# Attention softmax: moving the row-max subtraction from the Vector engine into PSUM, with the exponential read straight from the score banks

A Trainium2 kernel in raw Bass, reviewed for correctness before it was run.

## The reference

~~~python
import numpy as np
import jax
import jax.numpy as jnp
def _softmax(x, axis=-1):
    return jax.nn.softmax(x, axis=axis)
def _gelu(x):
    return jax.nn.gelu(x, approximate=True)
def _silu(x):
    return jax.nn.silu(x)
def _sigmoid(x):
    return jax.nn.sigmoid(x)
def _layernorm(x, axis=-1, eps=1e-05):
    m = jnp.mean(x, axis=axis, keepdims=True)
    v = jnp.var(x, axis=axis, keepdims=True)
    return (x - m) / jnp.sqrt(v + eps)
def _scatter_add(tgt, idx, src, axis=0):
    return tgt.at[idx].add(src)
def _segment_sum(src, seg, n):
    return jax.ops.segment_sum(src, seg, n)
kernel_name = 'mk_adaln_ffn_d2_seqx_r8_8e9ffb'
def setup_inputs(seed: int=0):
    np.random.seed(seed)
    _w = jnp.asarray
    def _rec_inputs():
        import jax
        import jax.numpy as jnp
        _rk = jax.random.key(seed)
        x = -0.0002071 + 1 * jax.random.normal(jax.random.fold_in(_rk, 1), (128, 32, 128), jnp.float32)
        _lenS = 32 - jax.random.randint(jax.random.fold_in(_rk, 7), (128,), 0, max(1, 32 // 4) + 1, jnp.int32)
        _lenS2 = 32 - jax.random.randint(jax.random.fold_in(_rk, 8), (128,), 0, max(1, 32 // 4) + 1, jnp.int32)
        cond_8 = jax.random.uniform(jax.random.fold_in(_rk, 11), (128, 8), jnp.float32, 0.0, 0.983423)
        return (x, cond_8)
    x, cond_8 = _rec_inputs()
    def _L0_cond_setup():
        import jax, jax.numpy as jnp
        import numpy as np
        R = 16
        ALPHA = 32.0
        SCALING = ALPHA / R
        key = jax.random.key(seed)
        ks = jax.random.split(key, 6)
        B, T, C, O, E = (16, 1500, 128, 128, 8)
        x = jax.random.normal(ks[0], (B, T, C), dtype=jnp.float32)
        w = jax.random.uniform(ks[1], (B, E), dtype=jnp.float32)
        W_base = jax.random.normal(ks[2], (O, C), dtype=jnp.float32) * 0.02
        b_base = jax.random.normal(ks[3], (O,), dtype=jnp.float32) * 0.02
        As = jax.random.normal(ks[4], (E, R, C), dtype=jnp.float32) * 0.02
        Bs = jax.random.normal(ks[5], (E, O, R), dtype=jnp.float32) * 0.02
        return {'x': x, 'w': w, 'W_base': W_base, 'b_base': b_base, 'As': As, 'Bs': Bs}
    _L0_cond_all = _L0_cond_setup()
    _L0_cond_in = {k: v for k, v in _L0_cond_all.items() if k in ('W_base', 'b_base', 'As', 'Bs')}
    del _L0_cond_all
    def _L0_ffn_setup():
        import jax, jax.numpy as jnp
        import numpy as np
        FEATURES = 128
        D_IN = 128
        def fp8_gemm_optimized(x, input_scale, kernel, kernel_scale):
            s_in = input_scale[0]
            s_k = kernel_scale[0]
            x_q = (x.astype(jnp.float32) / s_in).astype(jnp.float8_e4m3fn)
            k_q = (kernel.astype(jnp.float32) / s_k).astype(jnp.float8_e4m3fn)
            y = jnp.dot(x_q.astype(jnp.float32), k_q.astype(jnp.float32), preferred_element_type=jnp.float32)
            return y * (s_in * s_k)
        key = jax.random.key(seed)
        kx, kk, kb = jax.random.split(key, 3)
        x = jax.random.normal(kx, (4, 1024, D_IN), dtype=jnp.float32)
        limit = np.sqrt(6.0 / (D_IN + FEATURES)).astype(np.float32)
        kernel = jax.random.uniform(kk, (D_IN, FEATURES), dtype=jnp.float32, minval=-limit, maxval=limit).astype(jnp.bfloat16)
        input_scale = jnp.ones((1,), dtype=jnp.float32)
        kernel_scale = jnp.ones((1,), dtype=jnp.float32)
        bias = jnp.zeros((FEATURES,), dtype=jnp.bfloat16)
        return {'x': x, 'kernel': kernel, 'input_scale': input_scale, 'kernel_scale': kernel_scale, 'bias': bias}
    _L0_ffn_all = _L0_ffn_setup()
    _L0_ffn_in = {k: v for k, v in _L0_ffn_all.items() if k in ('kernel', 'input_scale', 'kernel_scale', 'bias')}
    del _L0_ffn_all
    def _L1_cond_setup():
        import jax, jax.numpy as jnp
        import numpy as np
        key = jax.random.key(seed)
        k1, k2, k3, k4, k5 = jax.random.split(key, 5)
        B, N, T, O, G = (32, 32, 128, 128, 8)
        x = jax.random.normal(k1, (B, N, T), dtype=jnp.float32)
        y = jax.random.uniform(k2, (B, G), dtype=jnp.float32)
        weight = jax.random.normal(k3, (G, O, T), dtype=jnp.float32) * (1.0 / np.sqrt(T))
        mask = jax.random.uniform(k4, (O, T), dtype=jnp.float32)
        bias = jax.random.normal(k5, (O,), dtype=jnp.float32)
        return {'x': x, 'y': y, 'weight': weight, 'mask': mask, 'bias': bias}
    _L1_cond_all = _L1_cond_setup()
    _L1_cond_in = {k: v for k, v in _L1_cond_all.items() if k in ('weight', 'mask', 'bias')}
    del _L1_cond_all
    def _L1_ffn_setup():
        import jax, jax.numpy as jnp
        import numpy as np
        B, S, H, NH, E, F = (4, 128, 128, 16, 8, 512)
        D = H // NH
        EPS = 1e-05
        def _layernorm(x, g, b):
            mu = jnp.mean(x, axis=-1, keepdims=True)
            var = jnp.var(x, axis=-1, keepdims=True)
            return (x - mu) * jax.lax.rsqrt(var + EPS) * g + b
        key = jax.random.key(seed)
        ks = jax.random.split(key, 16)
        s = 0.02
        return {'x': jax.random.normal(ks[0], (B, S, H), jnp.float32), 'ln1_g': jnp.ones((H,), jnp.float32), 'ln1_b': jnp.zeros((H,), jnp.float32), 'ln2_g': jnp.ones((H,), jnp.float32), 'ln2_b': jnp.zeros((H,), jnp.float32), 'wq': jax.random.normal(ks[1], (H, H), jnp.float32) * s, 'bq': jnp.zeros((H,), jnp.float32), 'wk': jax.random.normal(ks[2], (H, H), jnp.float32) * s, 'bk': jnp.zeros((H,), jnp.float32), 'wv': jax.random.normal(ks[3], (H, H), jnp.float32) * s, 'bv': jnp.zeros((H,), jnp.float32), 'wo': jax.random.normal(ks[4], (H, H), jnp.float32) * s, 'bo': jnp.zeros((H,), jnp.float32), 'gate_w': jax.random.normal(ks[5], (H, E), jnp.float32) * s, 'gate_b': jnp.zeros((E,), jnp.float32), 'w1': jax.random.normal(ks[6], (E, H, F), jnp.float32) * s, 'b1': jnp.zeros((E, F), jnp.float32), 'w2': jax.random.normal(ks[7], (E, F, H), jnp.float32) * s, 'b2': jnp.zeros((E, H), jnp.float32)}
    _L1_ffn_all = _L1_ffn_setup()
    _L1_ffn_in = {k: v for k, v in _L1_ffn_all.items() if k in ('ln1_g', 'ln1_b', 'ln2_g', 'ln2_b', 'wq', 'bq', 'wk', 'bk', 'wv', 'bv', 'wo', 'bo', 'gate_w', 'gate_b', 'w1', 'b1', 'w2', 'b2')}
    del _L1_ffn_all
    return {'x': x, 'cond_8': cond_8, 'L0_cond_W_base': _L0_cond_in['W_base'], 'L0_cond_b_base': _L0_cond_in['b_base'], 'L0_cond_As': _L0_cond_in['As'], 'L0_cond_Bs': _L0_cond_in['Bs'], 'L0_ffn_kernel': _L0_ffn_in['kernel'], 'L0_ffn_input_scale': _L0_ffn_in['input_scale'], 'L0_ffn_kernel_scale': _L0_ffn_in['kernel_scale'], 'L0_ffn_bias': _L0_ffn_in['bias'], 'L1_cond_weight': _L1_cond_in['weight'], 'L1_cond_mask': _L1_cond_in['mask'], 'L1_cond_bias': _L1_cond_in['bias'], 'L1_ffn_ln1_g': _L1_ffn_in['ln1_g'], 'L1_ffn_ln1_b': _L1_ffn_in['ln1_b'], 'L1_ffn_ln2_g': _L1_ffn_in['ln2_g'], 'L1_ffn_ln2_b': _L1_ffn_in['ln2_b'], 'L1_ffn_wq': _L1_ffn_in['wq'], 'L1_ffn_bq': _L1_ffn_in['bq'], 'L1_ffn_wk': _L1_ffn_in['wk'], 'L1_ffn_bk': _L1_ffn_in['bk'], 'L1_ffn_wv': _L1_ffn_in['wv'], 'L1_ffn_bv': _L1_ffn_in['bv'], 'L1_ffn_wo': _L1_ffn_in['wo'], 'L1_ffn_bo': _L1_ffn_in['bo'], 'L1_ffn_gate_w': _L1_ffn_in['gate_w'], 'L1_ffn_gate_b': _L1_ffn_in['gate_b'], 'L1_ffn_w1': _L1_ffn_in['w1'], 'L1_ffn_b1': _L1_ffn_in['b1'], 'L1_ffn_w2': _L1_ffn_in['w2'], 'L1_ffn_b2': _L1_ffn_in['b2']}
def reference(x, cond_8, L0_cond_W_base, L0_cond_b_base, L0_cond_As, L0_cond_Bs, L0_ffn_kernel, L0_ffn_input_scale, L0_ffn_kernel_scale, L0_ffn_bias, L1_cond_weight, L1_cond_mask, L1_cond_bias, L1_ffn_ln1_g, L1_ffn_ln1_b, L1_ffn_ln2_g, L1_ffn_ln2_b, L1_ffn_wq, L1_ffn_bq, L1_ffn_wk, L1_ffn_bk, L1_ffn_wv, L1_ffn_bv, L1_ffn_wo, L1_ffn_bo, L1_ffn_gate_w, L1_ffn_gate_b, L1_ffn_w1, L1_ffn_b1, L1_ffn_w2, L1_ffn_b2):
    import jax
    import jax.numpy as jnp
    def _L0_cond_ref(x, w, W_base, b_base, As, Bs):
        import jax, jax.numpy as jnp
        import numpy as np
        R = 16
        ALPHA = 32.0
        SCALING = ALPHA / R
        out = jnp.einsum('btc,oc->bto', x, W_base) + b_base
        h = jnp.einsum('btc,erc->bter', x, As)
        lora = jnp.einsum('bter,eor,be->bto', h, Bs, w)
        return out + lora * SCALING
    def _L0_ffn_ref(x, kernel, input_scale, kernel_scale, bias):
        import jax, jax.numpy as jnp
        import numpy as np
        FEATURES = 128
        D_IN = 128
        def fp8_gemm_optimized(x, input_scale, kernel, kernel_scale):
            s_in = input_scale[0]
            s_k = kernel_scale[0]
            x_q = (x.astype(jnp.float32) / s_in).astype(jnp.float8_e4m3fn)
            k_q = (kernel.astype(jnp.float32) / s_k).astype(jnp.float8_e4m3fn)
            y = jnp.dot(x_q.astype(jnp.float32), k_q.astype(jnp.float32), preferred_element_type=jnp.float32)
            return y * (s_in * s_k)
        dtype = jnp.bfloat16
        x = x.astype(dtype)
        orig_shape = x.shape
        x2 = x.reshape(-1, x.shape[-1])
        y = fp8_gemm_optimized(x2, input_scale, kernel, kernel_scale)
        y = y.astype(dtype) + bias
        return y.reshape(orig_shape[:-1] + (FEATURES,))
    def _L1_cond_ref(x, y, weight, mask, bias):
        import jax, jax.numpy as jnp
        import numpy as np
        masked_w = weight * mask[None, :, :]
        w_bot = jnp.einsum('bg,got->bot', y, masked_w)
        return jnp.einsum('bnt,bot->bno', x, w_bot) + bias
    def _L1_ffn_ref(x, ln1_g, ln1_b, ln2_g, ln2_b, wq, bq, wk, bk, wv, bv, wo, bo, gate_w, gate_b, w1, b1, w2, b2):
        import jax, jax.numpy as jnp
        import numpy as np
        B, S, H, NH, E, F = (4, 128, 128, 16, 8, 512)
        D = H // NH
        EPS = 1e-05
        def _layernorm(x, g, b):
            mu = jnp.mean(x, axis=-1, keepdims=True)
            var = jnp.var(x, axis=-1, keepdims=True)
            return (x - mu) * jax.lax.rsqrt(var + EPS) * g + b
        b, s, h = x.shape
        hn = _layernorm(x, ln1_g, ln1_b)
        q = (hn @ wq + bq).reshape(b, s, NH, D).transpose(0, 2, 1, 3)
        k = (hn @ wk + bk).reshape(b, s, NH, D).transpose(0, 2, 1, 3)
        v = (hn @ wv + bv).reshape(b, s, NH, D).transpose(0, 2, 1, 3)
        scores = jnp.einsum('bhqd,bhkd->bhqk', q, k) / jnp.sqrt(jnp.float32(D))
        attn = jax.nn.softmax(scores, axis=-1)
        o = jnp.einsum('bhqk,bhkd->bhqd', attn, v)
        o = o.transpose(0, 2, 1, 3).reshape(b, s, h)
        x = x + (o @ wo + bo)
        hn2 = _layernorm(x, ln2_g, ln2_b).reshape(-1, h)
        logits = hn2 @ gate_w + gate_b
        idx = jnp.argmax(logits, axis=-1)
        mid = jax.nn.relu(jnp.einsum('th,ehf->etf', hn2, w1) + b1[:, None, :])
        y = jnp.einsum('etf,efh->eth', mid, w2) + b2[:, None, :]
        moe = y[idx, jnp.arange(hn2.shape[0])]
        return x + moe.reshape(b, s, h)
    x = x + _L0_ffn_ref(_L0_cond_ref(x, cond_8, L0_cond_W_base, L0_cond_b_base, L0_cond_As, L0_cond_Bs), L0_ffn_kernel, L0_ffn_input_scale, L0_ffn_kernel_scale, L0_ffn_bias)
    x = x + _L1_ffn_ref(_L1_cond_ref(x, cond_8, L1_cond_weight, L1_cond_mask, L1_cond_bias), L1_ffn_ln1_g, L1_ffn_ln1_b, L1_ffn_ln2_g, L1_ffn_ln2_b, L1_ffn_wq, L1_ffn_bq, L1_ffn_wk, L1_ffn_bk, L1_ffn_wv, L1_ffn_bv, L1_ffn_wo, L1_ffn_bo, L1_ffn_gate_w, L1_ffn_gate_b, L1_ffn_w1, L1_ffn_b1, L1_ffn_w2, L1_ffn_b2)
    return x
_drawn_inputs = setup_inputs
def setup_inputs(seed=0):
    import zlib
    import numpy as np
    out = dict(_drawn_inputs(seed))
    spreads = {'L0_ffn_bias': (0.0, 0.1),
     'L1_ffn_ln1_g': (1.0, 0.6),
     'L1_ffn_ln1_b': (0.0, 0.8),
     'L1_ffn_ln2_g': (1.0, 0.2),
     'L1_ffn_ln2_b': (0.0, 0.291),
     'L1_ffn_bq': (0.0, 0.8),
     'L1_ffn_bk': (0.0, 0.8),
     'L1_ffn_bv': (0.0, 0.427),
     'L1_ffn_bo': (0.0, 0.1),
     'L1_ffn_gate_b': (0.0, 0.1),
     'L1_ffn_b1': (0.0, 0.438),
     'L1_ffn_b2': (0.0, 0.1)}
    factors = {'L1_ffn_wq': 8.0, 'L1_ffn_wk': 8.0}
    for name, (base, spread) in spreads.items():
        noise = np.random.default_rng([zlib.crc32(name.encode()), seed]).standard_normal(out[name].shape)
        drawn = base * np.exp(spread * noise) if base else spread * noise
        out[name] = jnp.asarray(drawn.astype(out[name].dtype))
    for name, factor in factors.items():
        out[name] = (out[name] * factor).astype(out[name].dtype)
    return out
~~~

## The kernel before

This version passed the check below.

Parts that the change does not touch are left out, as marked.

~~~python
from contextlib import ExitStack
import numpy as np
import concourse.bass as bass
from concourse import mybir
F32 = mybir.dt.float32
BF16 = mybir.dt.bfloat16
U32 = mybir.dt.uint32
ALU = mybir.AluOpType
ACT = mybir.ActivationFunctionType
AX = mybir.AxisListType
P = 128
B, S, H = 128, 32, 128
N_TOK = B * S
G = 8
R = 16
LORA_SCALE = 2.0
NH, D = 16, 8
E, F = 8, 512
EPS = 1e-5
CHUNK = 512
NC = N_TOK // CHUNK
CB = CHUNK // S
NG = CHUNK // P
GB = P // S
HQ = 4
NI = H // 32
FB = F // P
ROW = 2 * H + 1
REGION = N_TOK + P
NT = (N_TOK + E * (P - 1)) // P
SNAP = 6
# ... lines 32 to 34 left out
NEARLY = 2
PAD_ID = 65536.0
FP8_MAX_IN = 464.0
F32_MAX = 3.4028234e38
MIX_BANK = (1, 2, 1, 3)
FIRST_STEPS, FIRST_PAIR = 20, 15
SECOND_STEPS, SECOND_PAIR = 20, 15
SETUP_STEPS = 13
W1_WIDTH = F + FB + H
PACK = [
    [("lora_a", H), ("w_base", H), ("lora_b", H), ("lora_w", B), ("b_base", 1), ("s_in", 1), ("s_k", 1)],
    [("mask_o", 16), ("y_rep", B), ("mix_w", G * H), ("mix_mask", G * H)],
    [("ident", P), ("wq", H), ("wk", H), ("wv", H), ("wo", H), ("gate_w", E), ("ln1_g", 1), ("ln1_b", 1),
     ("ln2_g", 1), ("ln2_b", 1), ("bq", 1), ("bk", 1), ("mask_h", HQ), ("mix_bias", H), ("bv", 1), ("bo", H),
     ("gate_b", E), ("upper", P), ("ids", N_TOK // P), ("region", E), ("rank8", E), ("tile_no", 1),
     ("tile_at", 1), ("expert_no", E), ("octal", 4 * NF2)],
    [("w2", E * F)],
]
WIDTH = [sum(w for _, w in part) for part in PACK]
def build(nc, x_t, packs, w1, kernel8, bias8, out):
    ctx = ExitStack()
    with ctx:
        def sb(name, shape, dt=F32):
            return ctx.enter_context(nc.sbuf_tensor(name, shape, dt))
        names = """in0 in1 in2 in3 in8 consts mix_masked setup setup2 bias8_out bias_mm x_in0 x_in1
            h_mm hs u_mm u_out uv uvs pow2 guard gv q8 y_mm y_out yb2 x1 ybd wb_mm wb_out
            z_mm x1_tr x1_tok z ln1 rstd1 nmr1 hn hn_tr hn_t qkv_mm q_out kx_out v_out zb
            s_mm smax ssub sexp st sums rsum recip rcx pv_mm rt_mm diag0 diag o_t
            wo_mm xp ln2 rstd2 nmr2 hn2 resid tr2 hn2_t gate_mm pick rank_mm ids slot scattered
            sched1 sched2 pads rows_in0 rows_in1 rows_in2 rows_in3 w1_in0 w1_in1 w1_in2 w1_in3 t_tr t_xt mid_mm relu_a relu_v out_mm
            tiles_tr1 tiles_tr2 res fin stored0 stored1 stored2 stored3 held_pe held_dve held_pool""".split()
        sem = {n: ctx.enter_context(nc.semaphore(n)) for n in names}
        def wait(eng, name, value):
            if isinstance(value, int) and value <= 0:
                return
            eng.wait_ge(sem[name], value)
        def wait_turn(eng, name, s, u, turns):
            wait(eng, f"{name}{u}", (16 // turns) * (s - u) + 16)
        def hold(eng, name):
            eng.sem_inc(sem[name], 1)
        pk = [sb(f"pack{n}_sb", [P, w]) for n, w in enumerate(WIDTH)]
        col = {}
        for n, part in enumerate(PACK):
            at = 0
            for name, w in part:
                col[name] = pk[n][:, at:at + w]
# ... lines 81 to 90 left out
        s_out = sb("s_out", [P, 1])
        bk_mask = sb("bk_mask", [P, HQ])
        minus_half = sb("minus_half", [P, NG])
        ones_b = sb("ones_b", [P, P], BF16)
# ... lines 95 to 169 left out
        so = ctx.enter_context(nc.psum_tensor("so", [P, 4, 512], F32))
        dn = [ctx.enter_context(nc.psum_tensor(f"d{n}", [P, 512], F32)) for n in range(4)]
        routed = nc.dram_tensor("routed", [(E + 1) * REGION, ROW], F32).ap()
# ... lines 173 to 194 left out
        def setup_k8_dve(dve):
# ... lines 196 to 210 left out
            dve.wait_ge(done, 12)
            dve.tensor_tensor(k8[:, :], k8f[:, :], k8_magic[:, :], ALU.subtract).then_inc(done, 1)
            dve.wait_ge(done, 13)
        def setup2_dve(dve):
# ... lines 215 to 272 left out
        def moe_pe(pe):
            expert = expert_words(pe)
            def turn(s):
                wait_turn(pe, "rows_in", s, s % 4, 4)
                if s == 0:
                    wait(pe, "o_t", NC - 1)
                if s == NEARLY:
                    wait(pe, "o_t", NC)
                wait(pe, "t_xt", before(s) + 1)
                pe.transpose(bank_turn(s), rin[s % 4][:, 0:H], col["ident"]).then_inc(sem["t_tr"], 1)
            def hidden(s):
                wait_turn(pe, "w1_in", s, s % 4, 4)
# ... lines 285 to 288 left out
                if s == NEARLY:
                    wait(pe, "o_t", NC)
                wait(pe, "t_xt", s + 1)
                wait(pe, "relu_a", 3 * (before(s) + 1))
# ... lines 293 to 321 left out
        def moe_act(act):
            def normed(s):
                wait(act, "t_tr", s + 1)
                wait(act, "mid_mm", s - 1)
                act.activation(xt[s % 2][:, :], bank_turn(s), ACT.Identity, bias=col["ln2_b"],
                               scale=col["ln2_g"]).then_inc(sem["t_xt"], 1)
            def relu(s):
                wait(act, "mid_mm", s + 1)
# ... lines 330 to 339 left out
        def tables_dve(dve):
# ... lines 341 to 343 left out
            def linker(name):
                count = [0]
                def link(ins, ends=True):
                    count[0] += 1
                    ins.then_inc(sem[name], 1)
# ... lines 349 to 410 left out
        def moe_dve(dve):
            def relu(s):
                wait(dve, "mid_mm", s + 1)
                wait(dve, "out_mm", s - 1)
                dve.tensor_scalar(mid[s % 2][:, 3, :], bank_mid(s, 3), w1s[s % 4][:, F + 3:F + 4], 0.0,
                                  ALU.add, ALU.max).then_inc(sem["relu_v"], 1)
            def finish(s):
                u = s % 4
# ... lines 419 to 427 left out
        def moe_pool(pool):
# ... lines 429 to 438 left out
            def store(s):
# ... lines 440 to 443 left out
                pool.indirect_dma_start(out, bass.IndirectOffsetOnAxis(id_u[u][:, 0:1], 0), ob[u][:, :], None,
                                        bounds_check=N_TOK - 1, oob_is_err=False).then_inc(sem[f"stored{u}"], 16)
            def step(s):
                if not ends(s):
# ... lines 448 to 465 left out
        def _(sp):
# ... lines 467 to 469 left out
            def iteration(a, n, j, m, p):
                if a is not None:
                    wait(sp, "x1", a - 1)
                    sp.dma_start(xb[:, p, :], x_t[:, bass.ds(a * CHUNK, CHUNK)]).then_inc(sem[f"x_in{p}"], 16)
                if isinstance(a, int) and a < 3:
                    sp.dma_start(pk[a + 1][:, :], packs[a + 1]).then_inc(sem[f"in{a + 1}"], 16)
            run(sp, iteration)
# ... lines 477 to 480 left out
        def _(pe):
            turn, hidden, output, step = moe_pe(pe)
            def late(m):
                return isinstance(m, int) and m >= NC - 2
            def mix(a, k):
                for u in range(2):
                    blk = 2 * k + u
                    mm = pe.matmul(dn[MIX_BANK[k]][:, u * 256:(u + 1) * 256], col["mix_w"][:, blk * P:(blk + 1) * P],
                                   ybd[:, :, :].rearrange("p o b -> p (o b)"), start=True, stop=True)
                mm.then_inc(sem["wb_mm"], 1)
            def scores(blocks):
                for i in blocks:
                    f = slice(32 * i, 32 * i + 32)
                    for g in range(NG):
                        for b in range(GB):
                            mm = pe.matmul(so[32 * b:32 * b + 32, i, g * P:(g + 1) * P],
                                           qt[f, (g * GB + b) * S:(g * GB + b + 1) * S],
                                           kx[f, g * GB + b, :, :].rearrange("p h s -> p (h s)"),
                                           start=True, stop=True, tile_position=(32 * i, 32 * b))
                    mm.then_inc(sem["s_mm"], 1)
            def values(groups_of):
                for g in groups_of:
                    for b in range(GB):
                        f = slice(32 * b, 32 * b + 32)
                        for i in range(NI):
                            mm = pe.matmul(so[32 * i:32 * i + 32, b, g * P:(g + 1) * P],
                                           v[f, g, 32 * i:32 * i + 32], pt[f, i, g * P:(g + 1) * P],
                                           start=True, stop=True, tile_position=(32 * b, 32 * i))
                return mm
            def iteration(a, n, j, m, p):
                q = 1 - p
                if a is not None:
                    wait_turn(pe, "x_in", a, p, 2)
                    wait(pe, "q_out", a - 1)
                    pe.matmul(dn[0][:, :], col["lora_a"], xb[:, p, :], start=True, stop=True).then_inc(sem["h_mm"], 1)
                    wait(pe, "y_out", a)
                    pe.matmul(dn[2][:, :], col["w_base"], xb[:, p, :], start=True, stop=False)
                    wait(pe, "hs", a + 1)
                    pe.matmul(dn[2][:, :], col["lora_b"], hs[:, :], start=False, stop=True).then_inc(sem["u_mm"], 1)
                if isinstance(a, int) and a == 0:
                    pe.wait_ge(sem["setup2"], 1)
                    pe.matmul(dn[3][:, 0:H], bv_b[:, :], col["wo"], start=True, stop=True).then_inc(sem["bias_mm"], 1)
                if m is not None:
                    wait(pe, "o_t", m + 1)
                    wait(pe, "v_out", m + 2 if not isinstance(m, int) else min(m + 2, NC))
                    wait(pe, "hn2_t", m)
                    if isinstance(m, int) and m == NC - 1:
                        wait(pe, "slot", 5 * m)
                    for g in range(NG):
                        mm = pe.matmul(dn[3][:, g * P:(g + 1) * P], o_t[:, g, :, :].rearrange("p b s -> p (b s)"),
                                       col["wo"], start=True, stop=True)
                    mm.then_inc(sem["wo_mm"], 1)
                if j is not None:
                    wait(pe, "o_t", j)
                    wait(pe, "q_out", j + 1)
                    wait(pe, "kx_out", HQ * (j + 1))
                    hold(pe, "held_pe")
                    scores(range(0, 2))
                if late(m) and m == NC - 2:
                    wait(pe, "hn_t", NC)
                    wait(pe, "y_out", NC)
                    wait(pe, "sched1", FIRST_PAIR)
                    pairs_pe(pe, dn[2], "tiles_tr1")
                if late(m) and m == NC - 1:
                    turn(2)
                    output(1)
                    hidden(2)
                    turn(3)
                    step(2)
                    step(3)
                if a is not None:
                    wait(pe, "ybd", a + 1)
                    wait(pe, "wb_out", 4 * a)
                    if m is not None:
                        wait(pe, "o_t", m + 1)
                    pe.wait_ge(sem["mix_masked"], 1)
                    mix(a, 0)
                if n is not None:
                    wait(pe, "x1", n + 1)
                    wait(pe, "wb_out", 4 * (n + 1))
                    wait(pe, "hs", a + 1 if a is not None else NC)
                    wait(pe, "q_out", n)
                    for g in range(NG):
                        for b in range(GB):
                            c = g * GB + b
                            mm = pe.matmul(dn[0][32 * b:32 * b + 32, g * P:(g + 1) * P],
                                           x1[:, q, c * S:(c + 1) * S], wb[:, c, :], start=True, stop=True)
                    mm.then_inc(sem["z_mm"], 1)
                if j is not None:
                    scores(range(2, 3))
                if m is not None:
                    wait(pe, "hn2", NG * (m + 1))
                    wait(pe, "xp", m + 1)
                    for g in range(NG):
                        mm = pe.transpose(dn[3][:, g * P:(g + 1) * P], rows[:, g, 0:H], col["ident"])
                    mm.then_inc(sem["tr2"], 1)
                if j is not None:
                    scores(range(3, NI))
                if late(m) and m == NC - 2:
                    turn(0)
                if a is not None:
                    wait(pe, "u_out", a + 1)
                    mix(a, 1)
                    wait(pe, "wb_out", 4 * a + 1)
                    mix(a, 2)
                    if m is not None:
                        wait(pe, "hn2_t", m + 1)
                    elif n is not None:
                        wait(pe, "v_out", n)
                    else:
                        pe.wait_ge(sem["setup2"], 5)
                    mix(a, 3)
                if late(m) and m == NC - 1:
                    step(4)
                if m is not None:
                    wait(pe, "hn2_t", m + 1)
                    if n is not None:
                        wait(pe, "z", n + 1)
                    else:
                        wait(pe, "slot", 5 * m)
                    for g in range(NG):
                        mm = pe.matmul(gates(m)[:, g * E:(g + 1) * E], hn2_t[:, g * P:(g + 1) * P], col["gate_w"],
                                       start=True, stop=True)
                    mm.then_inc(sem["gate_mm"], 1)
                if j is not None:
                    if late(m) and m == NC - 2:
                        hidden(0)
                        turn(1)
                    wait(pe, "st", NI * (j + 1))
                    hold(pe, "held_pe")
                    values(range(0, 1))
                if late(m) and m == NC - 1:
                    step(5)
                if n is not None:
# ... lines 615 to 617 left out
                    for g in range(NG):
                        mm = pe.transpose(dn[2][:, g * P:(g + 1) * P], hn[:, g * P:(g + 1) * P], col["ident"])
                    mm.then_inc(sem["hn_tr"], 1)
                if j is not None:
                    values(range(1, 2))
                if n is not None:
# ... lines 624 to 627 left out
                    for g in range(NG):
                        mm = pe.transpose(dn[3][:, g * P:(g + 1) * P], x1[:, q, g * P:(g + 1) * P], col["ident"])
                    mm.then_inc(sem["x1_tr"], 1)
                    wait(pe, "hn_t", n + 1)
                    pe.matmul(dn[1][:, :], col["wk"], hn_t[:, :], start=True, stop=True).then_inc(sem["qkv_mm"], 1)
                if m is not None:
                    wait(pe, "pick", 6 * (m + 1))
# ... lines 635 to 646 left out
                if n is not None:
                    if m is not None:
                        wait(pe, "slot", 5 * m + 2)
                    pe.matmul(dn[0][:, :], col["wq"], hn_t[:, :], start=True, stop=True).then_inc(sem["qkv_mm"], 1)
                if a is not None:
                    wait(pe, "q8", 2 * (a + 1))
                    wait(pe, "wb_out", 4 * a + 2)
                    if n is not None:
                        wait(pe, "hn_t", n + 1)
                    if isinstance(a, int) and a == 0:
                        pe.wait_ge(sem["setup"], SETUP_STEPS)
                    pe.matmul(dn[2][:, :], k8[:, :], q8[:, :], start=True, stop=True).then_inc(sem["y_mm"], 1)
                if j is not None:
                    values(range(3, NG)).then_inc(sem["pv_mm"], 1)
                if n is not None:
                    wait(pe, "x1_tok", n + 1)
                    for g in range(NG):
                        mm = pe.matmul(dn[3][:, g * P:(g + 1) * P], hn_t[:, g * P:(g + 1) * P], col["wv"],
                                       start=True, stop=True)
                    mm.then_inc(sem["qkv_mm"], 1)
                if j is not None:
                    wait(pe, "rcx", j + 1)
                    wait(pe, "kx_out", HQ * (n + 1) if n is not None else HQ * NC)
                    if isinstance(j, int) and j == NC - 1:
                        wait(pe, "slot", 5 * (NC - 1))
                    for g in range(NG):
                        mm = pe.transpose(turned_back(j)[:, g * P:(g + 1) * P],
                                          rc[:, g * NH:(g + 1) * NH, :].rearrange("p h d -> p (h d)"), col["ident"])
                    mm.then_inc(sem["rt_mm"], 1)
                if late(m) and m == NC - 2:
                    hidden(1)
            pe.wait_ge(sem["in0"], 16)
            run(pe, iteration)
            for s in range(6, 10):
                step(s)
            wait(pe, "sched2", SECOND_PAIR)
            pairs_pe(pe, dn[3], "tiles_tr2")
            for s in range(10, NT1):
                step(s)
            turn(NT1)
            hidden(NT1)
            turn(NT1 + 1)
            for s in range(NT1, NT):
                step(s)
        @block.scalar
        def _(act):
            normed, relu, step = moe_act(act)
            def exponentials(j, blocks):
                for i in blocks:
                    wait(act, "ssub", NI * j + i + 1)
                    act.activation(pr[:, i, :], pr[:, i, :], ACT.Exp, scale=float(D) ** -0.5).then_inc(sem["sexp"], 1)
            def mix_out(a, k):
                wait(act, "wb_mm", 4 * a + k + 1)
                wait(act, "z_mm", a)
                act.activation(wb[:, :, 32 * k:32 * k + 32].rearrange("p b (u o) -> p b u o", u=2),
                               dn[MIX_BANK[k]][:, :].rearrange("p (u o b) -> p b u o", u=2, o=16),
                               ACT.Copy).then_inc(sem["wb_out"], 1)
            def iteration(a, n, j, m, p):
                q = 1 - p
                if a is not None:
                    wait(act, "u_mm", a + 1)
                    act.activation(ub[:, :], dn[2][:, :], ACT.Identity, bias=col["b_base"]).then_inc(sem["u_out"], 1)
                    wait(act, "u_out", a + 1)
                    wait(act, "pow2", a)
                    wait(act, "guard", a)
                    act.activation(uv[:, :], ub[:, :], ACT.Copy, scale=r_in[:, 0:1]).then_inc(sem["uv"], 1)
                    wait(act, "gv", a)
                    act.activation(uvs[:, :], ub[:, :], ACT.Copy, scale=r_in20[:, 0:1]).then_inc(sem["uvs"], 1)
                if j is not None:
                    exponentials(j, range(0, 1))
                last = isinstance(m, int) and m == NC - 1
                if last:
                    normed(2)
# ... lines 720 to 722 left out
                if m is not None:
                    wait(act, "nmr2", m + 1)
                    wait(act, "scattered", 16 * NG * m)
                    for g in range(NG):
                        act.activation(rows[:, g, 0:H], xp[:, g * P:(g + 1) * P], ACT.Identity,
                                       bias=nmr2[:, g:g + 1], scale=rs2[:, 1, g:g + 1]).then_inc(sem["hn2"], 1)
                if j is not None:
                    exponentials(j, range(1, 2))
# ... lines 731 to 736 left out
                if m is not None:
                    wait(act, "tr2", m + 1)
                    wait(act, "gate_mm", m)
                    act.activation(hn2_t[:, :], dn[3][:, :], ACT.Identity, bias=col["ln2_b"],
                                   scale=col["ln2_g"]).then_inc(sem["hn2_t"], 1)
                if j is not None:
                    exponentials(j, range(3, NI))
# ... lines 744 to 749 left out
                if n is not None:
                    wait(act, "nmr1", n + 1)
                    wait(act, "hn_tr", n)
                    for g in range(NG):
                        act.activation(hn[:, g * P:(g + 1) * P], z[:, g * P:(g + 1) * P], ACT.Identity,
                                       bias=nmr[:, g:g + 1], scale=rs[:, 1, g:g + 1]).then_inc(sem["hn"], 1)
                if a is not None:
                    mix_out(a, 2)
                    mix_out(a, 3)
                if n is not None:
                    wait(act, "hn_tr", n + 1)
                    wait(act, "qkv_mm", 3 * n)
                    act.activation(hn_t[:, :], dn[2][:, :], ACT.Identity, bias=col["ln1_b"],
                                   scale=col["ln1_g"]).then_inc(sem["hn_t"], 1)
                    wait(act, "x1_tr", n + 1)
                    wait(act, "resid", n - 1)
                    act.activation(x1_tok[:, q, :], dn[3][:, :], ACT.Copy).then_inc(sem["x1_tok"], 1)
                    wait(act, "qkv_mm", 3 * n + 1)
                    wait(act, "s_mm", NI * n)
                    for h in range(HQ):
                        act.activation(kx[:, :, h, :], dn[1][:, :].rearrange("p (b s) -> p b s", s=S), ACT.Identity,
                                       bias=bk_mask[:, h:h + 1], scale=col["mask_h"][:, h:h + 1]).then_inc(sem["kx_out"], 1)
                if j is not None:
                    wait(act, "recip", j + 1)
                    wait(act, "rt_mm", j)
                    act.activation(rc[:, :, :], r64[:, :].unsqueeze(2).to_broadcast([P, NG * NH, D]),
                                   ACT.Copy).then_inc(sem["rcx"], 1)
                if n is not None:
                    wait(act, "qkv_mm", 3 * n + 2)
                    act.activation(qt[:, :], dn[0][:, :], ACT.Identity, bias=col["bq"]).then_inc(sem["q_out"], 1)
                if a is not None:
                    wait(act, "y_mm", a + 1)
                    wait(act, "yb2", a)
                    act.activation(yb[:, :], dn[2][:, :], ACT.Copy, scale=s_out[:, 0:1]).then_inc(sem["y_out"], 1)
                if j is not None:
                    wait(act, "pv_mm", j + 1)
                    wait(act, "o_t", j)
                    act.activation(acc[:, :, :], heads_out(0), ACT.Copy,
                                   scale=col["mask_h"][:, 0:1]).then_inc(sem["diag0"], 1)
                if isinstance(m, int) and m == NC - 2:
                    relu(1)
                if n is not None:
                    wait(act, "qkv_mm", 3 * n + 3)
                    wait(act, "pv_mm", n)
                    act.activation(v[:, :, :], groups(dn[3][:, :]), ACT.Copy).then_inc(sem["v_out"], 1)
            def between(act):
# ... lines 796 to 811 left out
        def _(dve):
# ... lines 813 to 822 left out
            def pick(m):
# ... lines 824 to 826 left out
                wait(dve, "pick", 6 * m + 1)
                dve.tensor_reduce(lmax[:, :], lg[:, :, :], AX.X, ALU.max).then_inc(sem["pick"], 1)
                wait(dve, "pick", 6 * m + 2)
                dve.tensor_tensor(oh[:, :, :], lg[:, :, :], lmax[:, :].unsqueeze(2).to_broadcast([P, NG, E]),
                                  ALU.is_equal).then_inc(sem["pick"], 1)
                wait(dve, "pick", 6 * m + 3)
                dve.tensor_tensor(lg[:, :, :], oh[:, :, :], over_groups(col["rank8"]),
                                  ALU.mult).then_inc(sem["pick"], 1)
                wait(dve, "pick", 6 * m + 4)
                dve.tensor_reduce(lmax[:, :], lg[:, :, :], AX.X, ALU.max).then_inc(sem["pick"], 1)
                wait(dve, "pick", 6 * m + 5)
                dve.tensor_tensor(oh_b[:, :, :], lg[:, :, :], lmax[:, :].unsqueeze(2).to_broadcast([P, NG, E]),
                                  ALU.is_equal).then_inc(sem["pick"], 1)
            def place(m, p):
                q = 1 - p
                wait(dve, "rank_mm", m + 1)
                dve.tensor_tensor(pos[:, :, :], gates(m)[:, 64:64 + NG * E].rearrange("p (g e) -> p g e", e=E),
                                  over_groups(base[:, q, :]), ALU.add).then_inc(sem["slot"], 1)
                dve.tensor_tensor(base[:, p, :], gates(m)[:, 64 + NG * E:64 + (NG + 1) * E], base[:, q, :],
                                  ALU.add).then_inc(sem["slot"], 1)
                wait(dve, "slot", 5 * m + 2)
                dve.tensor_tensor(pos[:, :, :], pos[:, :, :], oh_b[:, :, :], ALU.mult).then_inc(sem["slot"], 1)
                wait(dve, "slot", 5 * m + 3)
                dve.tensor_reduce(slot_f[:, :], pos[:, :, :], AX.X, ALU.add).then_inc(sem["slot"], 1)
                wait(dve, "slot", 5 * m + 4)
                wait(dve, "scattered", 16 * NG * m)
                dve.tensor_copy(slot[:, :], slot_f[:, :]).then_inc(sem["slot"], 1)
            def shifted(j, blocks):
                for i in blocks:
                    s = so[:, i, :].rearrange("p (n s) -> p n s", s=S)
                    m16 = mx[:, i * NG * HQ:(i + 1) * NG * HQ]
                    wait(dve, "s_mm", NI * j + i + 1)
                    dve.tensor_reduce(m16, s, AX.X, ALU.max).then_inc(sem["smax"], 1)
                    wait(dve, "smax", NI * j + i + 1)
                    wait(dve, "st", NI * j)
                    wait(dve, "sums", 3 * j)
                    dve.tensor_tensor(pr[:, i, :].rearrange("p (n s) -> p n s", s=S), s,
                                      m16.unsqueeze(2).to_broadcast([P, NG * HQ, S]),
                                      ALU.subtract).then_inc(sem["ssub"], 1)
            def other_head(j, h):
                wait(dve, "diag", 3 * j + h - 1)
                dve.scalar_tensor_tensor(acc[:, :, :], heads_out(h), col["mask_h"][:, h:h + 1], acc[:, :, :],
                                         ALU.mult, ALU.add).then_inc(sem["diag"], 1)
            def turned(j, i):
                wait(dve, "sexp", NI * j + i + 1)
                wait(dve, "pv_mm", j)
                dve.transpose(pt[:, i, :], pr[:, i, :]).then_inc(sem["st"], 1)
            def iteration(a, n, j, m, p):
                q = 1 - p
                if a is not None:
                    wait(dve, "h_mm", a + 1)
                    wait(dve, "u_mm", a)
                    dve.tensor_tensor(hs[:, :].rearrange("p (b s) -> p b s", s=S),
                                      dn[0][:, :].rearrange("p (b s) -> p b s", s=S),
                                      col["lora_w"][:, bass.ds(a * CB, CB)].unsqueeze(2).to_broadcast([P, CB, S]),
                                      ALU.mult).then_inc(sem["hs"], 1)
                if isinstance(a, int) and a == 0:
                    setup_k8_dve(dve)
                    setup2_dve(dve)
                if m is not None:
                    other_head(m, 3)
                    wait(dve, "diag", 3 * (m + 1))
                    wait(dve, "rt_mm", m + 1)
                    wait(dve, "wo_mm", m)
                    dve.tensor_tensor(o_t[:, :, :, :].rearrange("p g b s -> p b g s"),
                                      acc[:, :, :].rearrange("p (b g) s -> p b g s", b=GB),
                                      turned_back(m)[:, :].rearrange("p (g b s) -> p b g s", g=NG, b=GB),
                                      ALU.mult).then_inc(sem["o_t"], 1)
                    wait(dve, "wo_mm", m + 1)
                    wait(dve, "zb", m + 1)
                    wait(dve, "resid", m)
                    wait(dve, "hn2", NG * m)
                    dve.tensor_tensor(xp[:, :], dn[3][:, :], zb[:, q, :], ALU.add).then_inc(sem["xp"], 1)
                    wait(dve, "xp", m + 1)
                    norm(bn2, mv2, lambda g: xp[:, g * P:(g + 1) * P], "ln2", m)
                if j is not None:
                    shifted(j, range(0, 1))
                early, last = (isinstance(m, int) and m == k for k in (NC - 2, NC - 1))
                if last:
                    finish(1)
                    relu(2)
                if m is not None:
                    wait(dve, "rstd2", 2 * (m + 1))
                    dve.scalar_tensor_tensor(nmr2[:, :], mv2[:, :, 0], -1.0, rs2[:, 1, :], ALU.mult,
                                             ALU.mult).then_inc(sem["nmr2"], 1)
                if early:
                    first_b()
                if last:
                    step(2)
                    step(3)
                if j is not None:
                    shifted(j, range(1, 2))
                if n is not None:
                    wait(dve, "z_mm", n + 1)
                    wait(dve, "zb", n)
                    wait(dve, "hn", NG * n)
                    dve.tensor_tensor(groups(z[:, :]), groups(dn[0][:, :]), over_groups(col["mix_bias"]),
                                      ALU.add).then_inc(sem["z"], 1)
                    wait(dve, "z", n + 1)
                    norm(bn, mv, lambda g: z[:, g * P:(g + 1) * P], "ln1", n)
                if j is not None:
                    shifted(j, range(2, 3))
                if n is not None:
                    wait(dve, "rstd1", 2 * (n + 1))
                    dve.scalar_tensor_tensor(nmr[:, :], mv[:, :, 0], -1.0, rs[:, 1, :], ALU.mult,
                                             ALU.mult).then_inc(sem["nmr1"], 1)
                if j is not None:
                    shifted(j, range(3, NI))
                if j is not None:
                    turned(j, 0)
                    turned(j, 1)
                if j is not None:
                    turned(j, 2)
                    turned(j, 3)
                if last:
                    step(4)
                if m is not None:
                    pick(m)
                if early:
                    relu(0)
                if last:
                    step(5)
                if a is not None:
                    wait(dve, "uv", a + 1)
                    dve.tensor_scalar(magic[:, :].bitcast(U32), uv[:, :].bitcast(U32), 0x7F800000, 0x00400000,
                                      ALU.bitwise_and, ALU.bitwise_or).then_inc(sem["pow2"], 1)
                    wait(dve, "pow2", a + 1)
                    wait(dve, "gv", a + 1)
                    dve.scalar_tensor_tensor(gv[:, :], magic[:, :], 1.5 * 2.0 ** -6, gv[:, :], ALU.max,
                                             ALU.add).then_inc(sem["q8"], 1)
                if j is not None:
                    wait(dve, "sums", 3 * (j + 1))
                    dve.tensor_reduce(t1[:, :].rearrange("p (g i h) -> p i g h", g=NG, i=NI),
                                      t4[:, :, :].rearrange("p (i g h) s -> p i g h s", i=NI, g=NG), AX.X,
                                      ALU.add).then_inc(sem["rsum"], 1)
                    wait(dve, "rsum", j + 1)
                    wait(dve, "rcx", j)
                    dve.reciprocal(r64[:, :], t1[:, :]).then_inc(sem["recip"], 1)
                if a is not None:
                    wait(dve, "q8", 2 * a + 1)
                    wait(dve, "y_mm", a)
                    dve.scalar_tensor_tensor(q8[:, :], magic[:, :], 1.5 * 2.0 ** -6, gv[:, :], ALU.max,
                                             ALU.subtract).then_inc(sem["q8"], 1)
                if m is not None:
                    place(m, p)
                if early:
                    finish(0)
                if a is not None:
                    if isinstance(a, int) and a == 0:
                        dve.wait_ge(sem["bias8_out"], 1)
                    wait(dve, "y_out", a + 1)
                    wait(dve, "x1", a)
                    dve.tensor_scalar(yb2[:, :], yb[:, :], bias8f[:, 0:1], None, ALU.add).then_inc(sem["yb2"], 1)
                if j is not None:
                    wait(dve, "diag0", j + 1)
                    other_head(j, 1)
                    other_head(j, 2)
# ... lines 984 to 1000 left out
        def _(pool):
# ... lines 1002 to 1017 left out
            def iteration(a, n, j, m, p):
# ... lines 1019 to 1049 left out
                if j is not None:
                    e32 = pr[:, :, :].rearrange("p i (n s) -> p (i n) s", s=S)
                    wait(pool, "sexp", NI * (j + 1))
                    pool.tensor_tensor(t16[:, :, :], e32[:, :, 0:16], e32[:, :, 16:32], ALU.add).then_inc(sem["sums"], 1)
                if j is not None:
                    wait(pool, "sums", 3 * j + 1)
                    pool.tensor_tensor(t8[:, :, :], t16[:, :, 0:8], t16[:, :, 8:16], ALU.add).then_inc(sem["sums"], 1)
                    wait(pool, "sums", 3 * j + 2)
                    wait(pool, "rsum", j)
                    pool.tensor_tensor(t4[:, :, :], t8[:, :, 0:4], t8[:, :, 4:8], ALU.add).then_inc(sem["sums"], 1)
                if n is not None:
                    wait(pool, "z", n + 1)
# ... lines 1062 to 1115 left out
def kernel(**inputs):
# ... lines 1117 to 1126 left out
    parts = shape_constants() | {
# ... lines 1128 to 1134 left out
        "y_rep": np.tile(a["cond_8"].T, (16, 1)),
# ... lines 1136 to 1153 left out
    dram = {name: nc.dram_tensor(name, x.shape, mybir.dt.from_np(x.dtype), kind="ExternalInput").ap()
            for name, x in arrays.items()}
    out = nc.dram_tensor("out", (N_TOK, H), F32, kind="ExternalOutput").ap()
# ... lines 1157 to 1160 left out
~~~

## The change

The softmax no longer has the Vector engine write shifted scores into `pr`. `maxima` reduces each score block to its negated row maxima in `mx`, and `less_max` on the Tensor engine adds them to the scores in PSUM by multiplying the identity with a broadcast view of `mx`. The Scalar engine then takes `Exp` directly from `so[:, i, :]` into `pr`. This removes a 512-wide PSUM-source subtraction per block from the busy Vector engine, and the new semaphore `sub_mm` replaces `ssub`.

~~~diff
--- before.py
+++ after.py
@@ -58,9 +58,9 @@
             return ctx.enter_context(nc.sbuf_tensor(name, shape, dt))
         names = """in0 in1 in2 in3 in8 consts mix_masked setup setup2 bias8_out bias_mm x_in0 x_in1
             h_mm hs u_mm u_out uv uvs pow2 guard gv q8 y_mm y_out yb2 x1 ybd wb_mm wb_out
             z_mm x1_tr x1_tok z ln1 rstd1 nmr1 hn hn_tr hn_t qkv_mm q_out kx_out v_out zb
-            s_mm smax ssub sexp st sums rsum recip rcx pv_mm rt_mm diag0 diag o_t
+            s_mm smax sub_mm sexp st sums rsum recip rcx pv_mm rt_mm diag0 diag o_t
             wo_mm xp ln2 rstd2 nmr2 hn2 resid tr2 hn2_t gate_mm pick rank_mm ids slot scattered
             sched1 sched2 pads rows_in0 rows_in1 rows_in2 rows_in3 w1_in0 w1_in1 w1_in2 w1_in3 t_tr t_xt mid_mm relu_a relu_v out_mm
             tiles_tr1 tiles_tr2 res fin stored0 stored1 stored2 stored3 held_pe held_dve held_pool""".split()
         sem = {n: ctx.enter_context(nc.semaphore(n)) for n in names}
@@ -497,8 +497,14 @@
                                            qt[f, (g * GB + b) * S:(g * GB + b + 1) * S],
                                            kx[f, g * GB + b, :, :].rearrange("p h s -> p (h s)"),
                                            start=True, stop=True, tile_position=(32 * i, 32 * b))
                     mm.then_inc(sem["s_mm"], 1)
+            def less_max(j, blocks):
+                for i in blocks:
+                    wait(pe, "smax", NI * j + i + 1)
+                    pe.matmul(so[:, i, :].rearrange("p (n s) -> p n s", s=S), col["ident"],
+                              mx[:, i * NG * HQ:(i + 1) * NG * HQ].unsqueeze(2).to_broadcast([P, NG * HQ, S]),
+                              start=False, stop=True, skip_group_check=True).then_inc(sem["sub_mm"], 1)
             def values(groups_of):
                 for g in groups_of:
                     for b in range(GB):
                         f = slice(32 * b, 32 * b + 32)
@@ -554,8 +560,10 @@
                     if m is not None:
                         wait(pe, "o_t", m + 1)
                     pe.wait_ge(sem["mix_masked"], 1)
                     mix(a, 0)
+                if j is not None:
+                    less_max(j, range(0, 1))
                 if n is not None:
                     wait(pe, "x1", n + 1)
                     wait(pe, "wb_out", 4 * (n + 1))
                     wait(pe, "hs", a + 1 if a is not None else NC)
@@ -567,21 +575,28 @@
                                            x1[:, q, c * S:(c + 1) * S], wb[:, c, :], start=True, stop=True)
                     mm.then_inc(sem["z_mm"], 1)
                 if j is not None:
                     scores(range(2, 3))
+                    less_max(j, range(1, 2))
                 if m is not None:
                     wait(pe, "hn2", NG * (m + 1))
                     wait(pe, "xp", m + 1)
                     for g in range(NG):
                         mm = pe.transpose(dn[3][:, g * P:(g + 1) * P], rows[:, g, 0:H], col["ident"])
                     mm.then_inc(sem["tr2"], 1)
                 if j is not None:
                     scores(range(3, NI))
+                    less_max(j, range(2, 3))
                 if late(m) and m == NC - 2:
                     turn(0)
+                if j is not None and a is None:
+                    less_max(j, range(3, NI))
                 if a is not None:
                     wait(pe, "u_out", a + 1)
                     mix(a, 1)
+                if j is not None and a is not None:
+                    less_max(j, range(3, NI))
+                if a is not None:
                     wait(pe, "wb_out", 4 * a + 1)
                     mix(a, 2)
                     if m is not None:
                         wait(pe, "hn2_t", m + 1)
@@ -692,10 +707,12 @@
         def _(act):
             normed, relu, step = moe_act(act)
             def exponentials(j, blocks):
                 for i in blocks:
-                    wait(act, "ssub", NI * j + i + 1)
-                    act.activation(pr[:, i, :], pr[:, i, :], ACT.Exp, scale=float(D) ** -0.5).then_inc(sem["sexp"], 1)
+                    wait(act, "sub_mm", NI * j + i + 1)
+                    wait(act, "st", NI * j)
+                    wait(act, "sums", 3 * j)
+                    act.activation(pr[:, i, :], so[:, i, :], ACT.Exp, scale=float(D) ** -0.5).then_inc(sem["sexp"], 1)
             def mix_out(a, k):
                 wait(act, "wb_mm", 4 * a + k + 1)
                 wait(act, "z_mm", a)
                 act.activation(wb[:, :, 32 * k:32 * k + 32].rearrange("p b (u o) -> p b u o", u=2),
@@ -850,20 +867,14 @@
                 dve.tensor_reduce(slot_f[:, :], pos[:, :, :], AX.X, ALU.add).then_inc(sem["slot"], 1)
                 wait(dve, "slot", 5 * m + 4)
                 wait(dve, "scattered", 16 * NG * m)
                 dve.tensor_copy(slot[:, :], slot_f[:, :]).then_inc(sem["slot"], 1)
-            def shifted(j, blocks):
+            def maxima(j, blocks):
                 for i in blocks:
-                    s = so[:, i, :].rearrange("p (n s) -> p n s", s=S)
-                    m16 = mx[:, i * NG * HQ:(i + 1) * NG * HQ]
                     wait(dve, "s_mm", NI * j + i + 1)
-                    dve.tensor_reduce(m16, s, AX.X, ALU.max).then_inc(sem["smax"], 1)
-                    wait(dve, "smax", NI * j + i + 1)
-                    wait(dve, "st", NI * j)
-                    wait(dve, "sums", 3 * j)
-                    dve.tensor_tensor(pr[:, i, :].rearrange("p (n s) -> p n s", s=S), s,
-                                      m16.unsqueeze(2).to_broadcast([P, NG * HQ, S]),
-                                      ALU.subtract).then_inc(sem["ssub"], 1)
+                    wait(dve, "sub_mm", NI * j)
+                    dve.tensor_reduce(mx[:, i * NG * HQ:(i + 1) * NG * HQ], so[:, i, :].rearrange("p (n s) -> p n s", s=S),
+                                      AX.X, ALU.max, negate=True).then_inc(sem["smax"], 1)
             def other_head(j, h):
                 wait(dve, "diag", 3 * j + h - 1)
                 dve.scalar_tensor_tensor(acc[:, :, :], heads_out(h), col["mask_h"][:, h:h + 1], acc[:, :, :],
                                          ALU.mult, ALU.add).then_inc(sem["diag"], 1)
@@ -899,9 +910,9 @@
                     dve.tensor_tensor(xp[:, :], dn[3][:, :], zb[:, q, :], ALU.add).then_inc(sem["xp"], 1)
                     wait(dve, "xp", m + 1)
                     norm(bn2, mv2, lambda g: xp[:, g * P:(g + 1) * P], "ln2", m)
                 if j is not None:
-                    shifted(j, range(0, 1))
+                    maxima(j, range(0, 1))
                 early, last = (isinstance(m, int) and m == k for k in (NC - 2, NC - 1))
                 if last:
                     finish(1)
                     relu(2)
@@ -914,9 +925,9 @@
                 if last:
                     step(2)
                     step(3)
                 if j is not None:
-                    shifted(j, range(1, 2))
+                    maxima(j, range(1, 2))
                 if n is not None:
                     wait(dve, "z_mm", n + 1)
                     wait(dve, "zb", n)
                     wait(dve, "hn", NG * n)
@@ -924,15 +935,15 @@
                                       ALU.add).then_inc(sem["z"], 1)
                     wait(dve, "z", n + 1)
                     norm(bn, mv, lambda g: z[:, g * P:(g + 1) * P], "ln1", n)
                 if j is not None:
-                    shifted(j, range(2, 3))
+                    maxima(j, range(2, 3))
                 if n is not None:
                     wait(dve, "rstd1", 2 * (n + 1))
                     dve.scalar_tensor_tensor(nmr[:, :], mv[:, :, 0], -1.0, rs[:, 1, :], ALU.mult,
                                              ALU.mult).then_inc(sem["nmr1"], 1)
                 if j is not None:
-                    shifted(j, range(3, NI))
+                    maxima(j, range(3, NI))
                 if j is not None:
                     turned(j, 0)
                     turned(j, 1)
                 if j is not None:
~~~

## The check

The check is the build for the chip, then a run in the instruction-level simulator with its race detector on. The run must end, and the outputs must be finite and agree with the reference within bounds. The ways it can end:

A. it passes
B. a data race: two accesses to the same memory (SBUF, PSUM or DRAM) that nothing orders, a PSUM bank conflict among them
C. a semaphore race: a wait that different increments can meet, or an increment or clear that is not ordered with a wait and can change what the wait sees
D. deadlock or hang: instructions wait on each other for ever, whether the build finds the cycle, the simulator stops, or the run times out
E. NaN or inf turns up in an output or on the way
F. wrong values: finite, but they differ from the reference by more than the check allows
G. a read of memory that was never written or still holds another tile's data, or an access out of bounds
H. the build refuses the kernel: no space, an operand or instruction that the hardware rules do not allow, or a check of the builder such as low-precision accumulation
I. the chip stops the program with an error

## The review, before the run

**Order on the score banks.** Block `i` owns bank `so[:, i, :]`, which is 512 fp32.
- `scores` writes it, and `maxima` reads it after `wait(dve, "s_mm", NI * j + i + 1)`.
- `less_max` writes it after `wait(pe, "smax", NI * j + i + 1)`, and `Exp` reads it after `wait(act, "sub_mm", NI * j + i + 1)`.
- `values` overwrites all four banks only after `st` reaches NI*(j+1). Each `turned` waits on `sexp`, so the Scalar reads are finished by then.
- The next `scores` waits on `o_t`, as before. No pair of accesses is left unordered, and concurrent work uses different banks.

**Order on `mx` and `pr`.** `wait(dve, "sub_mm", NI * j)` protects `mx` from the previous trip's matmuls. The Scalar engine is now the first writer of `pr`. It takes over both old guards, `st` at NI*j and `sums` at 3*j, which cover the transposes and the Pool reads.

**Counts.** `smax`, `sub_mm` and `sexp` each rise by four per `j`, once per block and in block order, on every branch of `a`. The two branches for block 3 exclude each other.

**Deadlock.**
- `less_max` 0 needs `maxima` 0, whose inputs `wo_mm` and `s_mm` are issued earlier on PE.
- `less_max` 1 needs `maxima` 1, which precedes `z` on the Vector engine.
- `less_max` 2 needs `z_mm`, already issued.
- `tr2` needs `hn2`, which the Scalar engine reaches after exponential 0 only.
- One place is not fully visible. At `m == NC - 2`, `turn(0)` now stands before `less_max` 3. If the load behind `rows_in0` sat behind Pool's `sums`, which wait for all exponentials, there would be a cycle. The omitted lines hide this.

**Shapes and numerics.** 16 maxima broadcast over 32 keys give 512 columns, one bank. The identity product returns `-max` and `negate=True` gives the right sign. The scale is still applied inside `Exp`.

**Accumulation bits: the least trusted place.** `less_max` uses `start=False`, so it adds only where the written-bit is set. The bits are left by `scores`, which issues, for each `g` and each `b`, a matmul into `so[32 * b:32 * b + 32, i, g * P:(g + 1) * P]` with `start=True, stop=True`.

The Trainium skill's page "PSUM — Partial Sum Buffer" says that a first matmul clears the bits over the whole 2 KiB bank in every quadrant it writes. It does not clear only its own columns. The data stays readable.

Trace quadrant `b` of bank `i`:
- g=0 sets bits on columns 0–127.
- g=1 clears the bank's bits and sets 128–255.
- g=2 clears again and sets 256–383.
- g=3 clears again and sets 384–511.

When `less_max` arrives, only columns 384–511 have their bits. There it adds and gives score − max. In columns 0–383 the bits are clear, so it overwrites the scores with `-max`.

The old code never accumulated onto the scores in these banks, so repeated `start=True` was harmless. `skip_group_check=True` sets aside the group check and does not set any bit.

**Consequence.** For token groups g=0..2 every key of a row and head gets the same exp(−max·scale). The sum is 32 times that value, so attention becomes a uniform 1/32. The scores are spread widely (`wq` and `wk` are scaled by 8), so the true softmax is far from uniform. Three quarters of the tokens get a wrong `o_t`, and some also get a different expert through `pick`.

Values should stay finite. With q and k entries of standard deviation about 3, the largest score is near 200. That gives exp(−70), whose reciprocal is in range. A maximum above roughly 260 would push the reciprocal to inf, which is unlikely.

A 3%, B 2%, C 1%, D 6%, E 4%, F 80%, G 1%, H 3%, I 0%.

Forecast: F

## The result

The version gave wrong values.

~~~text
output 0 (128, 32, 128): relative error 2.809e-02 (under 2e-2 is asked for); farthest at (58, 29, 35): -2.6606929302215576 for -3.74540114402771
~~~

## The repair

A later version passed the same check. Against the failing version:

~~~diff
--- before.py
+++ after.py
@@ -490,19 +490,20 @@
                 mm.then_inc(sem["wb_mm"], 1)
             def scores(blocks):
                 for i in blocks:
                     f = slice(32 * i, 32 * i + 32)
                     for g in range(NG):
                         for b in range(GB):
                             mm = pe.matmul(so[32 * b:32 * b + 32, i, g * P:(g + 1) * P],
                                            qt[f, (g * GB + b) * S:(g * GB + b + 1) * S],
                                            kx[f, g * GB + b, :, :].rearrange("p h s -> p (h s)"),
-                                           start=True, stop=True, tile_position=(32 * i, 32 * b))
+                                           start=(g == 0), stop=True, tile_position=(32 * i, 32 * b),
+                                           skip_group_check=True)
                     mm.then_inc(sem["s_mm"], 1)
             def less_max(j, blocks):
                 for i in blocks:
                     wait(pe, "smax", NI * j + i + 1)
                     pe.matmul(so[:, i, :].rearrange("p (n s) -> p n s", s=S), col["ident"],
                               mx[:, i * NG * HQ:(i + 1) * NG * HQ].unsqueeze(2).to_broadcast([P, NG * HQ, S]),
                               start=False, stop=True, skip_group_check=True).then_inc(sem["sub_mm"], 1)
             def values(groups_of):
                 for g in groups_of:
~~~

## Why

**The fault.** Two pieces of code disagree about PSUM's written-bits. `less_max` adds the negated maxima with `start=False`, so it needs the bit set on every one of a bank's 512 columns. `scores` fills that bank with four matmuls per 32-partition quadrant, one for each `g`, each carrying `start=True, stop=True`.

The Trainium skill's page "PSUM — Partial Sum Buffer" gives the rule. A first matmul clears the bits, not the data, over the whole 2 KiB bank in the quadrants it writes. It then sets only the columns it writes.

For quadrant `b` of bank `i`, the output is `so[32 * b:32 * b + 32, i, g * P:(g + 1) * P]`:
- g=0 sets columns 0–127.
- g=1 clears the bank and sets 128–255.
- g=2 clears and sets 256–383.
- g=3 clears and sets 384–511.

All scores are still in place, so `maxima` reads correct data and `mx` is right. `less_max` then adds on columns 384–511. On columns 0–383 it overwrites each score with `-max`.

`Exp` therefore sees the same number for all 32 keys of a row and head when g is 0, 1 or 2. After division by the sum, the attention there is a uniform 1/32.

**The message.** The failure is finite and moderate. The attention output passes through `wv` and `wo`, both drawn with a factor of 0.02, and is added to larger residual terms. A relative error of 2.809e-02 against 2e-2 fits that, although the figure was not derived from the inputs.

The reported element fits too. Batch 58 is 3·16 + 10, so it is block c=10 of its chunk. From c = g*GB + b with GB = 4, this gives g=2 and b=2, one of the three damaged groups.

**The repair.** `start=(g == 0)` is the cure. In each quadrant g=0 clears the bank's bits, including any left by earlier use, and sets columns 0–127. The matmuls for g=1 to 3 then meet clear bits on their own disjoint columns, so they overwrite the old data and set the bits. All 512 columns are marked when `less_max` arrives, and it adds everywhere.

The condition tests `g` and not `b`. Each `b` is its own quadrant, so each needs its own clear, and gets one.

The added `skip_group_check=True` in `scores` concerns the group check. The arithmetic above does not depend on it. Whether the check would refuse the kernel without it is not run. `less_max`, `maxima`, the semaphores and the `Exp` source are unchanged, and the repaired version passed, so the check found no fault in those parts.

**Not settled.** The run does not say how much of the error at (58, 29, 35) comes directly from the attention term and how much from a changed expert choice in `pick`. No per-group error is shown.

## On a chip

It would do the same harm on trn2: wrong attention for three of every four groups, with no error raised. This rests on the skill page "PSUM — Partial Sum Buffer", which reports the bank-wide clear per quadrant and the overwrite on clear bits as measured on silicon; this kernel itself was not run on a chip in what is shown.

## The review in hindsight

The review was right. The deciding step was to trace one quadrant of one bank through the four `g` matmuls and ask which columns still had their bits when `less_max` came: "only columns 384–511 have their bits". It also saw why the old code was immune, since nothing accumulated onto the scores in those banks.

One real flaw is that it never sized the error against the limit. It called the true softmax "far from uniform" and named wrong `o_t` rows and changed experts, but put no figure on the output error. The attention output reaches the result through two weights of factor 0.02, and the check failed at 2.809e-02 where 2e-2 is allowed. A wrong softmax could have slipped under the bound, so 80% for F rested on a magnitude that was not estimated.

The suspicion about `turn(0)` standing before `less_max` for block 3 came to nothing. The run ended, and the repaired version keeps that order and passes.

## What to carry to other kernels

When a change adds a `start=False` matmul onto a PSUM bank, list every earlier matmul into that bank and quadrant with its start flag, and write down which columns still have their bits. Several `start=True` matmuls side by side in one bank and quadrant do no harm through the bits while nothing accumulates there, but right after them only the last one's columns in that quadrant can be added to. For each new fill that will be accumulated onto, check that the first matmul in each bank and quadrant carries the start flag, that the later ones of that fill do not, and that they write disjoint columns; a matmul without the flag onto columns whose bits are set adds to the old data. Reading the bank back proves nothing about the bits, because the data survives the clear.
